# A change to a kernel

A Trainium2 kernel in raw Bass. Each change is traced through the code before it is run; then its result is given, and at the end why.

## The inputs

The reference program's inputs, by name, type and shape:

~~~text
x: float32 [3125, 256]
src: int32 [53125]
dst: int32 [53125]
edge_attr_10: float32 [53125, 10]
edge_attr_4: float32 [53125, 4]
L0_gnn_Wq: float32 [256, 256]
L0_gnn_bq: float32 [256]
L0_gnn_Wk: float32 [256, 256]
L0_gnn_bk: float32 [256]
L0_gnn_Wv: float32 [256, 256]
L0_gnn_bv: float32 [256]
L0_gnn_Ws: float32 [256, 256]
L0_gnn_bs: float32 [256]
L0_mix_Wqkv: float32 [1536, 256]
L0_mix_Wout: float32 [256, 512]
L0_mix_bout: float32 [256]
L0_ffn_gate_w: float32 [256, 8]
L0_ffn_gate_b: float32 [8]
L0_ffn_w1: float32 [8, 256, 1024]
L0_ffn_b1: float32 [8, 1024]
L0_ffn_w2: float32 [8, 1024, 256]
L0_ffn_b2: float32 [8, 256]
L1_gnn_w_00_0: float32 [64, 64]
L1_gnn_w_11_0: float32 [64, 64]
L1_gnn_w_01_1: float32 [64, 64]
L1_gnn_w_10_1: float32 [64, 64]
L1_gnn_fc_w1: float32 [10, 64]
L1_gnn_fc_w2: float32 [64, 1]
L1_mix_Wq: float32 [256, 256]
L1_mix_bq: float32 [256]
L1_mix_Wk: float32 [256, 256]
L1_mix_bk: float32 [256]
L1_mix_Wv: float32 [256, 256]
L1_mix_bv: float32 [256]
L1_mix_Wfc: float32 [256, 256]
L1_mix_bfc: float32 [256]
L1_ffn_W_gat: float32 [256, 16]
L1_ffn_att_src: float32 [4, 4]
L1_ffn_att_dst: float32 [4, 4]
L1_ffn_b_gat: float32 [16]
L1_ffn_ln_gamma: float32 [16]
L1_ffn_ln_beta: float32 [16]
L1_ffn_W1: float32 [4, 256, 512]
L1_ffn_b1: float32 [4, 512]
L1_ffn_W2: float32 [4, 512, 256]
L1_ffn_b2: float32 [4, 256]
L1_ffn_edge_index: int32 [2, 32768]
~~~

## The kernel

This version passes the check below. Parts that the changes do not touch are left out, as marked.

~~~python
import itertools
from contextlib import ExitStack
import concourse.bass as bass
from concourse import mybir
from concourse.bass import ds
F32 = mybir.dt.float32
I32 = mybir.dt.int32
BF = mybir.dt.bfloat16
ALU = mybir.AluOpType
ACT = mybir.ActivationFunctionType
AX = mybir.AxisListType
P = 128
N = 3125
D = 256
NB = (N + P - 1) // P
# ... lines 16 to 21 left out
NONODE = NPAD
E1 = 53125
C1 = (E1 + P - 1) // P
U = 8
# ... lines 26 to 28 left out
EG = 32768
CG = EG // P
C2 = (CG + NB + U - 1) // U * U
T2 = C2 + NB - 1
# ... lines 33 to 47 left out
    def __init__(self, eng, sem, base=0):
        self.eng, self.sem, self.base, self.n = eng, sem, base, 0
# ... lines 50 to 65 left out
    def sem(self, name):
        sem = self.nc.alloc_semaphore(name)
        Scope.used.append(sem)
        return sem
# ... lines 70 to 123 left out
class Steps:
    def __init__(self, nc, s, k, name, pairs, chunks, groups, e):
        self.nc, self.k, self.pairs, self.chunks, self.groups, self.e = nc, k, pairs, chunks, groups, e
# ... lines 127 to 150 left out
        self.flagged, self.blocked, self.loaded, self.cmp_done, self.spread, self.ready, self.got, self.chain, self.flipped, self.bdone = (
            s.sem(name + x) for x in ("flagged", "blocked", "loaded", "cmp_done", "spread", "ready", "got", "chain", "flipped", "bdone"))
    def load(self, sp):
        sp.dma_start(self.last_i[:, :], self.pairs[P:self.chunks * P + 1:P, 0:1].rearrange("c b -> b c"),
# ... lines 155 to 172 left out
    def store_flags(self, sp):
        e = self.e
        if e.flags_tab is not None:
            sp.wait_ge(self.flagged, 2)
            for j, x in enumerate((self.starts, self.ends)):
# ... lines 178 to 184 left out
    def flip(self, pe):
        pe.wait_ge(self.cmp_done, 2)
        for j, x in enumerate((self.rel_t, self.from_node)):
# ... lines 188 to 190 left out
    def gather(self, pool):
        windows = self.pairs.rearrange("a b -> (a b)").rearrange("(c w) -> c w", w=2 * P)
# ... lines 193 to 215 left out
    def cuts_end(self, dve):
        v, k, c, cut, groups, chunks = self.nc.vector, self.k, self.c, self.cut, self.groups, self.chunks
        c.link(v.tensor_reduce(cut[:, 0], self.below[:, :, :], AX.X, ALU.add))
# ... lines 219 to 242 left out
    def mark_flags(self, dve, j):
# ... lines 244 to 248 left out
        if self.e.flags_tab is not None:
            v.tensor_reduce(self.link[:, j], flags[:, :, :], AX.X, ALU.min).then_inc(self.flagged, 1)
# ... lines 251 to 255 left out
    def settle_rows(self, dve):
        v, c, e, groups = self.nc.vector, self.c, self.e, self.groups
        dve.wait_ge(self.flipped, 2)
        for j, x in enumerate((e.rel, e.src)):
# ... lines 260 to 273 left out
def segment_softmax(nc, k, name, groups, heads, score, valid, starts, ends, scale, x1, xnT):
    J = groups * heads // 4
    with Scope(nc) as s:
# ... lines 277 to 290 left out
        chain, turned, masked, summed, across, carried, back, final, expd, gone = (
            s.sem(name + q) for q in ("chain", "turned", "masked", "summed", "across", "carried", "back", "final", "expd", "gone"))
        with nc.Block(no_gpsimd_drain=True) as block:
            @block.tensor
            def _(pe):
# ... lines 296 to 304 left out
                for way in range(2):
                    pe.wait_ge(summed, way + 1)
# ... lines 307 to 334 left out
            def _(dve):
# ... lines 336 to 358 left out
                for way, (out, flags, data) in enumerate(((f, starts, x), (b, ends, f))):
# ... lines 360 to 362 left out
                    c.link(v.tensor_reduce(rst1[:, :], flags[:, :, :], AX.X, ALU.min))
                    v.tensor_copy(edge_rst[:, :, :], wide(rst1[:, :].unsqueeze(2), [P, groups, heads])).then_inc(summed, 1)
# ... lines 365 to 392 left out
class LayerStats:
# ... lines 394 to 397 left out
        self.noted, self.chain, self.inverse, self.rooted = (s.sem(name + q) for q in ("noted", "chain", "inverse", "rooted"))
    def block(self, b):
        self.nc.vector.bn_stats(self.parts[:, b, :], self.k.X[:, b, :]).then_inc(self.noted, 1)
# ... lines 401 to 404 left out
        parts, t, chain, inverse, rooted = self.parts, self.t, self.chain, self.inverse, self.rooted
# ... lines 406 to 425 left out
class Loads:
    def __init__(self, nc, s, k, pj, a):
# ... lines 428 to 433 left out
        loads = [(pj.Wqkv[:, :, j * D:(j + 1) * D], a["L0_gnn_" + w].rearrange("(c p) f -> p c f", p=P))
                 for j, w in enumerate(("Wq", "Wk", "Wv"))]
        loads += [(k.Ws[:, :, :], a["L0_gnn_Ws"].rearrange("(c p) f -> p c f", p=P))]
        loads += [(pj.bias_qkv[:, j * D:(j + 1) * D], a["L0_gnn_" + w].rearrange("(a f) -> a f", a=1))
                  for j, w in enumerate(("bq", "bk", "bv"))]
# ... lines 439 to 446 left out
        loads += [(self.fc[t][:, :, :], a["L1_mix_" + w].rearrange("(j p) c -> p j c", p=P)) for t, w in enumerate(("Wk", "Wv", "Wfc"))]
        loads += [(k.bias1[:, j * D:(j + 1) * D], a["L1_mix_" + w].rearrange("(a f) -> a f", a=1))
                  for j, w in enumerate(("bk", "bv", "bfc"))]
# ... lines 450 to 452 left out
        with nc.Block(no_gpsimd_drain=True) as block:
            @block.sync
            def _(sp):
                for g in range(NB // B5):
                    lo, hi = g * B5, min(g * B5 + B5, NB - 1)
                    sp.dma_start(k.X[:, lo:hi, :], a["x"][lo * P:hi * P, :].rearrange("(b p) d -> p b d", p=P)).then_inc(got_x[g], 16)
                sp.wait_ge(cleared, 1)
                sp.dma_start(k.X[0:LAST, NB - 1, :], a["x"][(NB - 1) * P:N, :]).then_inc(got_x[NB // B5 - 1], 16)
            @block.scalar
            def _(act):
                for to, of in loads:
                    act.dma_start(to, of, allow_slow_non_contiguous=True).then_inc(got_w, 16)
                for j, w in enumerate(("att_src", "att_dst")):
                    act.dma_start(k.gat_rows[:, j * 16:(j + 1) * 16],
                                 a["L1_ffn_" + w].rearrange("h e -> (h e)").rearrange("(a f) -> a f", a=1)).then_inc(got_w, 16)
                for j, w in enumerate(("b_gat", "ln_gamma", "ln_beta")):
# ... lines 469 to 471 left out
            def _(dve):
                nc.vector.memset(k.X[:, NB - 1, :], 0.0).then_inc(cleared, 1)
def turn_weights(nc, k, pj, ld, stats):
    with Scope(nc) as s:
# ... lines 476 to 481 left out
        with nc.Block(no_gpsimd_drain=True) as block:
            @block.tensor
            def _(pe):
                pe.wait_ge(ld.got_w, ld.count)
                for j, (x, _y) in enumerate(jobs):
# ... lines 487 to 490 left out
            def _(dve):
# ... lines 492 to 495 left out
                for j, (_x, y) in enumerate(jobs):
# ... lines 497 to 500 left out
def normed_block(nc, k, act, b, slot, sem):
    nc.scalar.activation(slot, k.X[:, ds(b, 1), :].rearrange("p b d -> p (b d)"), ACT.Identity,
                         bias=k.shift[:, ds(b, 1)], scale=k.rstd[:, ds(b, 1)]).then_inc(sem, 1)
AT_COUNT, AT_CUTS, AT_MARK = 1, 5, 11
def project0(nc, k, pj, q_parts, kv_tab, pairs, e):
    PER = 5
    LASTT = NB // B5 - 1
    with Scope(nc) as s:
# ... lines 509 to 524 left out
        normed, turned, kept, ab_done, ab_used, m_done, squared, k_kept, heads, chain, zeroed, centred, dotted = (
            s.sem("p0_" + q) for q in ("normed", "turned", "kept", "ab_done", "ab_used", "m_done", "squared", "k_kept", "heads",
                                       "chain", "zeroed", "centred", "dotted"))
# ... lines 528 to 531 left out
        steps = Steps(nc, s, k, "s1_", pairs, C1, G1, e)
        K8 = MH // 2
        with nc.Block(no_gpsimd_drain=True) as block:
# ... lines 535 to 644 left out
            def _(dve):
# ... lines 646 to 657 left out
                c.link(v.tensor_reduce(mean[:, :, :], heads_of, AX.X, ALU.add))
# ... lines 659 to 664 left out
                def turn(i, first=False, last=False):
                    c = Chain(dve, chain, i * (PER * B5))
                    for j in range(B5):
                        b = i * B5 + j
                        if not first:
# ... lines 670 to 677 left out
                        c.link(v.tensor_reduce(st[:, 0], sq[:, :, :], AX.X, ALU.add))
# ... lines 679 to 705 left out
                turn(0, first=True)
# ... lines 707 to 757 left out
def attention(nc, k, e, q_parts, kv_tab, acc):
# ... lines 759 to 764 left out
    with Scope(nc) as s:
# ... lines 766 to 795 left out
        (cleared, away, hotted, built, firsted, asked, multiplied, reduced, scored, turned, chain, cornered, crossed, linked, spread, maxed,
         fell, faded, squared, spanned, rescaled, returned, diffed, exped, weighted, summed, added) = (
            s.sem("at_" + q) for q in (
                "cleared", "away", "hotted", "built", "firsted", "asked", "multiplied", "reduced", "scored", "turned", "chain", "cornered",
                "crossed", "linked", "spread", "maxed", "fell", "faded", "squared", "spanned", "rescaled", "returned", "diffed", "exped",
                "weighted", "summed", "added"))
# ... lines 802 to 806 left out
        with nc.Block(no_gpsimd_drain=True) as block:
            @block.gpsimd
            def _(pool):
# ... lines 810 to 817 left out
                for t in range(T1):
                    if t >= RING * Q4 and t % B16 == 1:
                        weigh((t - RING * Q4) // B16)
                    if t >= RING * Q4:
                        pool.wait_ge(summed, t - RING * Q4 + 1)
# ... lines 823 to 853 left out
            def _(act):
# ... lines 855 to 868 left out
                def first(j):
# ... lines 870 to 875 left out
                def edge_hot(hh):
                    if hh >= halves:
                        return
                    if hh:
                        act.wait_ge(built, hh)
# ... lines 881 to 884 left out
                    if hh >= NEDGE:
                        act.wait_ge(summed, (hh - NEDGE + 1) * Q4)
                    a(hot_e[:, hh % NEDGE], away_e[:, :, :], ACT.Relu, bias=k.ones[:, 0:1], scale=-1.0).then_inc(built, 1)
# ... lines 888 to 892 left out
                for j in range(batches):
# ... lines 894 to 897 left out
                    for x, hh in enumerate(halves_of(j)):
                        act.wait_ge(got[hh % RING], 16 * Q4 * (hh // RING + 1))
                        a(kv[:, slot(hh), 2 * D:W + D], below[:, x * Q4:(x + 1) * Q4, :], ACT.Exp, scale=SCALE).then_inc(exped, 1)
                    first(j + 1)
# ... lines 902 to 910 left out
            def _(pe):
# ... lines 912 to 930 left out
                def attend(j, *xs):
                    for x in xs:
# ... lines 933 to 935 left out
                        if p >= 2:
                            pe.wait_ge(added, p - 1)
                        nc.tensor.matmul(ps_a[p % 2][:, 1, 0:W], nothing[:, 0:P], nothing[:, :], start=True, stop=False, skip_group_check=True)
                        pe.wait_ge(built, p // 2 + 1)
# ... lines 940 to 943 left out
                        for u in range(2):
# ... lines 945 to 951 left out
                            nc.tensor.matmul(to, hot_e[:, t // Q4 % NEDGE, t % Q4, :], kv[:, t % (RING * Q4), D:2 * D + H1],
                                             start=(u == 0), stop=(u == 1), skip_group_check=True).then_inc(summed, 1)
# ... lines 954 to 989 left out
            def _(dve):
# ... lines 991 to 1006 left out
                def reduce(S, x):
# ... lines 1008 to 1011 left out
                    v.tensor_reduce(score[:, hh // 4 % 2, x * Q4:(x + 1) * Q4, :],
                                    kv[:, slot(hh), 0:D].rearrange("p u (h d) -> p u h d", d=HD), AX.X, ALU.add).then_inc(reduced, 1)
# ... lines 1014 to 1021 left out
                def add(j, x):
# ... lines 1023 to 1025 left out
                    dve.wait_ge(summed, 2 * p + 2)
                    if p:
                        dve.wait_ge(added, p)
                    to = acc[:, ds(base[p // Q4][p % Q4], 2), :]
                    v.tensor_tensor(to, to, ps_a[p % 2][:, :, 0:W], ALU.add).then_inc(added, 1)
                def rescale(j):
# ... lines 1032 to 1036 left out
                    dve.wait_ge(added, j * U)
# ... lines 1038 to 1051 left out
                for j in range(batches + 1):
# ... lines 1053 to 1093 left out
                    if not last:
# ... lines 1095 to 1105 left out
                        c.link(v.tensor_reduce(enter[:, :], pick[:, :, :], AX.X, ALU.add))
# ... lines 1107 to 1118 left out
                dve.wait_ge(added, duos)
def combine0(nc, k, acc, stats):
    with Scope(nc) as s:
# ... lines 1122 to 1128 left out
        normed, turned, kept, done, chain = (s.sem("c0_" + q) for q in ("normed", "turned", "kept", "done", "chain"))
        HD = D // H1
        with nc.Block(no_gpsimd_drain=True) as block:
# ... lines 1132 to 1138 left out
            def _(pool):
                pool.wait_ge(ready, 1)
                for b in range(NB):
                    pool.wait_ge(normed, b + 1)
                    xb = k.X[:, b, :]
# ... lines 1144 to 1169 left out
            def _(dve):
# ... lines 1171 to 1180 left out
                def turn(i, last=False):
                    c = Chain(dve, chain, i * (3 * B5) + 2)
                    for j in range(B5):
                        b = i * B5 + j
                        xb = k.X[:, ds(b, 1), :].rearrange("p a d -> p (a d)")
# ... lines 1186 to 1220 left out
def experts0(nc, k, a, x0, buf, out_buf, pairs, pair, place_i):
# ... lines 1222 to 1224 left out
    with Scope(nc) as s:
# ... lines 1226 to 1236 left out
        scatter = Scatter(s, "x0_sc_", SORT_SCATTER, RETURN_SCATTER)
        NL = 4 + len(TC)
        with nc.Block(no_gpsimd_drain=True) as block:
            @block.sync
            def _(sp):
                for i in range(0, NE // 2):
                    for j in range(2):
                        e = i * 2 + j
                        sp.wait_ge(used, e + 1)
                        for c, (o, n) in enumerate(TC):
# ... lines 1247 to 1262 left out
            def _(pool):
                scatter.run(nc, k, pool, pairs, pair, place_i, pace=pace)
            @block.tensor
            def _(pe):
                pe.sem_inc(used, 2)
                def turn_rows(i, e, j):
                    pe.wait_ge(got[j], i * (16 * NL) + 16 * NL)
                    pe.wait_ge(kept, e + 1)
                    for c in range(KC):
                        for q, (o, n) in enumerate(TC):
                            ins = nc.tensor.transpose(ps_t[c][:, o:o + n], rows[0:n, j, q, c * P:(c + 1) * P], k.ident[0:n, 0:n])
                    ins.then_inc(turned, 1)
                def expert(i, j, last=False):
# ... lines 1276 to 1286 left out
                    for q, (o, n) in enumerate(TC):
# ... lines 1288 to 1301 left out
            def _(act):
                act.sem_inc(h_kept, 2)
                for i in range(0, NE // 2):
                    for j in range(2):
# ... lines 1306 to 1310 left out
                        for q, (o, n) in enumerate(TC):
# ... lines 1312 to 1315 left out
            def _(dve):
# ... lines 1317 to 1323 left out
                def turn(i, first=False, last=False):
                    for j in range(2):
# ... lines 1326 to 1328 left out
                        if not first:
                            dve.wait_ge(out[j], i * (16 * len(TC)))
                        for q, (o, n) in enumerate(TC):
# ... lines 1332 to 1334 left out
                turn(0, first=True)
# ... lines 1336 to 1338 left out
def return0(nc, k, out_buf, slot_i, factor, ef, angular, stats, pairs, pair, place_i, x0):
    with Scope(nc) as s:
# ... lines 1341 to 1344 left out
        chain, cleared, added = s.sem("re_chain"), s.sem("re_cleared"), s.sem("re_added")
# ... lines 1346 to 1348 left out
        scatter = Scatter(s, "re_sc_", RETURN_SCATTER, GRAM_SCATTER)
        with nc.Block(no_gpsimd_drain=True) as block:
# ... lines 1351 to 1365 left out
            def _(pool):
# ... lines 1367 to 1373 left out
                scatter.run(nc, k, pool, pairs, pair, place_i)
                ef.angles(pool, angular)
            @block.vector
            def _(dve):
# ... lines 1378 to 1383 left out
                for g in range(NB // B5):
                    yg, zg = y[:, g * B5:(g + 1) * B5, :], z[:, g * B5:(g + 1) * B5, :]
                    xg = k.X[:, g * B5:(g + 1) * B5, :]
# ... lines 1387 to 1400 left out
RETURN_SCATTER = C2 // U - 8
GRAM_SCATTER = RETURN_SCATTER + 2
MIX_SCATTER = GRAM_SCATTER + 4
def sort_and_route(nc, k, edge_index, pairs, pair, place_i, buf, slot_i, factor, ef, x0):
    turns = C2 // U
# ... lines 1406 to 1409 left out
    with Scope(nc) as s:
# ... lines 1411 to 1417 left out
        given = work[:, 0:4 * CG].bitcast(I32).rearrange("p (a c) -> p a c", a=2)
        digit_i = work[:, 0:4 * C2].bitcast(I32).rearrange("p (a c) -> p a c", a=2)
        loop = s.sb("so_loop", [P, 2, NB])
        digit = s.sb("so_digit", [P, 2, C2], BF)
        count_h = s.sb("so_count_h", [P, P], BF)
        later = x0.space
        assert later.shape[1] == C2 // U - 2 * LENT
        def lo(i):
            return early[i // LENT][:, i % LENT] if i < 2 * LENT else later[:, i - 2 * LENT]
        hi = s.sb("so_hi", [P, C2, NH], BF)
        upto = s.sb("so_upto", [P, C2, NH])
        not_before = s.sb("so_not_before", [P, P])
        flag = s.sb("so_flag", [P, NH, 2 * U])
        last = s.sb("so_last", [P, NH, 2 * U])
# ... lines 1432 to 1438 left out
        scatter = Scatter(s, "so_sc_", 0, SORT_SCATTER)
# ... lines 1440 to 1458 left out
        got, iotas, chain, cleared, high, hot, counted, kept, tabled, summed, based = (
            s.sem("so_" + q) for q in ("got", "iotas", "chain", "cleared", "high", "hot", "counted", "kept", "tabled", "summed", "based"))
        turned, lowered, alike, ordered, begun, rounded, split, found, picked, ended, placed = (
            s.sem("so_" + q) for q in ("turned", "lowered", "alike", "ordered", "begun", "rounded", "split", "found", "picked", "ended",
# ... lines 1463 to 1467 left out
            s.sem("r0_" + q) for q in ("asked", "exped", "chosen", "ranked", "routed", "zeroed", "emptied", "ready"))
        gone = [s.sem(f"r0_gone{x}") for x in range(XR)]
        ps_in, ps_all = (ps_t[q].rearrange("p u d -> p (u d)")[:, 0:NB * NE] for q in range(2))
        def looked(h):
            return ps_g[h][:, 0:2 * U * NH].rearrange("p (u a n) -> p u a n", u=U, a=2)
        with nc.Block(no_gpsimd_drain=True) as block:
            @block.sync
            def _(sp):
                sp.dma_start(given[:, 0, :], dst_v).then_inc(got, 16)
                sp.dma_start(given[:, 1, :], src_v).then_inc(got, 16)
                sp.wait_ge(zeroed, 1)
                sp.dma_start(buf[0:SLOTS, :].rearrange("s d -> (s d)").rearrange("(p m r) -> p m r", p=P, r=run),
                             wide(sent_rows[:, 0:2, :].rearrange("p x d -> p (x d)")[:, 0:run].unsqueeze(1),
                                  [P, per_part // run, run])).then_inc(emptied, 16)
# ... lines 1482 to 1488 stand in the diff
                ef.load(sp, 0, ef.AHEAD)
                per = KC * FE * 2 // (U * P)
                for load, first in ((x0.load1, 2 * LENT), (x0.load2, 2 * LENT + 2 * per)):
                    for e in range(2):
                        sp.wait_ge(turned, 2 * (first + (e + 1) * per))
                        load(sp, e)
            @block.gpsimd
            def _(pool):
                nc.gpsimd.memset(edge[:, 0], -1).then_inc(iotas, 1)
                nc.gpsimd.memset(edge[:, 1], NONODE).then_inc(iotas, 1)
                nc.gpsimd.memset(flag[:, :, 1:2 * U], 1.0).then_inc(cleared, 1)
                nc.gpsimd.memset(flag[:, :, 0:1], 0.0).then_inc(cleared, 1)
                pool.wait_ge(iotas, 2)
                pool.wait_ge(cleared, 2)
                pool.wait_ge(routed, 1)
                pool.wait_ge(emptied, 16)
                columns = scatter.turns * U
                def upto_turn(i):
                    return i if i <= NB else NB + (i - NB) * (columns - NB) // (turns - NB)
                for i in range(turns):
# ... lines 1509 to 1514 left out
                    for c in range(upto_turn(i), upto_turn(i + 1)):
                        if c >= 2 * U and c % U == 0:
                            pool.wait_ge(scatter.sent[c // U % 2], 16 * U * (c // U // 2))
                        pool.wait_ge(placed, max(c // U + 1, i))
                        scatter.one(nc, pairs, pair, place_i, c // U, c)
                for h in range(2):
                    pool.wait_ge(scatter.sent[h], 16 * U * (scatter.turns // 2))
# ... lines 1522 to 1524 left out
            def _(pe):
# ... lines 1526 to 1541 left out
                for i in range(turns):
                    pe.wait_ge(high, i // HP + 1)
# ... lines 1544 to 1594 left out
                nc.tensor.matmul(ps_b[:, 1, :], k.ones[:, :], tot[:, 0], start=True, stop=True).then_inc(summed, 1)
# ... lines 1596 to 1609 left out
            def _(act):
# ... lines 1611 to 1614 left out
                        normed_block(nc, k, act, i, xn[:, i % 2, :], normed)
                    if 1 <= i <= NB:
                        act.wait_ge(turned_x, i)
                        if i >= 3:
                            act.wait_ge(done, i - 2)
                        nc.scalar.activation(xT[:, (i - 1) % 2], ps_t[(i - 1) % 2][:, 0:KC, :], ACT.Copy).then_inc(kept_x, 1)
                    act.wait_ge(counted, i + 1)
                    nc.scalar.activation(upto[:, i * U:(i + 1) * U, :].rearrange("p u n -> p (u n)"), ps_c[i % 2], ACT.Copy).then_inc(kept, 1)
                act.wait_ge(asked, 1)
                nc.scalar.activation(rt[:, 1], rt[:, 0], ACT.Exp).then_inc(exped, 1)
                def row(b):
                    if b >= NB:
                        return
                    if b >= XR:
# ... lines 1629 to 1635 stand in the diff
                    h = i % 2
                    for q in range(2):
                        act.wait_ge(turned, 2 * i + q + 1)
                        if i >= 2:
                            act.wait_ge(sought, 2 * i - 3 + q)
                        nc.scalar.activation(lo_t[:, h, q * (U // 2):(q + 1) * (U // 2), :], ps_t[q][:, :, :], ACT.Copy).then_inc(lowered, 1)
                def round_start(i):
                    h = i % 2
                    act.wait_ge(begun, i + 1)
                    if i >= 2:
                        act.wait_ge(sought, 2 * i - 2)
                    nc.scalar.activation(part[:, h, :, 0, :], start[:, h], ACT.Copy).then_inc(rounded, 1)
                round_start(0)
                for i in range(turns):
# ... lines 1650 to 1654 left out
            def _(dve):
# ... lines 1656 to 1660 left out
                v.tensor_copy(pair[:, 0:CG, 0], given[:, 0, :])
                v.tensor_copy(pair[:, 0:CG, 1], given[:, 1, :])
                v.memset(pair[:, CG:C2, 0], NONODE)
                c.link(v.memset(pair[:, CG:C2, 1], 0))
# ... lines 1665 to 1669 left out
                v.tensor_copy(pair[:, CG:CG + NB, 0], loop[:, 1, :])
                c.link(v.tensor_copy(pair[:, CG:CG + NB, 1], loop[:, 0, :]))
                c.link(v.tensor_scalar(digit_i[:, 0, :], pair[:, :, 0], P - 1, None, ALU.bitwise_and))
                c.link(v.tensor_scalar(digit_i[:, 1, :], pair[:, :, 0], 7, None, ALU.arith_shift_right))
# ... lines 1674 to 1678 left out
                for i in range(turns):
                    if i % HP == 0:
                        v.tensor_tensor(hi[:, i * U:(i + HP) * U, :], wide(count_h[:, 0:NH].unsqueeze(1), [P, HP * U, NH]),
                                        wide(digit[:, 1, i * U:(i + HP) * U].unsqueeze(2), [P, HP * U, NH]), ALU.is_equal).then_inc(high, 1)
# ... lines 1683 to 1690 left out
                c.link(v.tensor_reduce(rr[:, 0], logits[:, :, :], AX.X, ALU.max))
                v.tensor_tensor(rt[:, 0], logits[:, :, :], wide(rr[:, 0].unsqueeze(2), S), ALU.subtract).then_inc(asked, 1)
                dve.wait_ge(exped, 1)
                v.tensor_reduce(rr[:, 1], rt[:, 1], AX.X, ALU.add)
                c.link(v.tensor_reduce(rr[:, 2], rt[:, 1], AX.X, ALU.max))
# ... lines 1696 to 1699 left out
                c.link(v.tensor_reduce(rr[:, 4], rt[:, 2], AX.X, ALU.min))
# ... lines 1701 to 1709 left out
                c.link(v.tensor_reduce(rr[:, 5], rt[:, 5], AX.X, ALU.add))
# ... lines 1711 to 1730 left out
                dve.wait_ge(summed, 1)
# ... lines 1732 to 1752 left out
                def finish(i):
# ... lines 1754 to 1759 left out
                    v.tensor_reduce(place[:, :], pick[:, :, :, :].rearrange("p u a n -> p u (a n)"), AX.X, ALU.add).then_inc(reduced, 1)
                    dve.wait_ge(reduced, i + 1)
                    v.tensor_copy(place_i[:, i * U:(i + 1) * U], place[:, :]).then_inc(placed, 1)
                begin(0)
                begin(1)
                divide(0)
                for i in range(turns):
                    order(i)
                    if i + 1 < turns:
                        divide(i + 1)
                    if i >= 1:
                        finish(i - 1)
                    if i + 2 < turns:
                        begin(i + 2)
# ... lines 1774 to 1783 stand in the diff
            in_=pair[:, c, :], in_offset=None).then_inc(self.sent[i % 2], 16)
    def run(self, nc, k, pool, pairs, pair, place_i, pace=None):
# ... lines 1786 to 1799 stand in the diff
    LOADS = C1 * P // LD
    AHEAD = 4
    def __init__(self, nc, s, a, attr, emb, e, scale):
        Q, W2, T = self.Q, self.W2, self.TILES
        assert C1 * P % self.LD == 0 and T * 32 == P and 10 * W2 <= 32
        self.nc, self.a, self.e, self.scale, self.emb_loads = nc, a, e, scale, emb
        self.emb_space = s.sb("ef_emb", [P, 2, 2 * Q])
        self.emb = self.emb_space[:, :, :].rearrange("p a (b q) -> p (a b) q", q=Q)
        self.w1 = s.sb("ef_w1", [P, 64 * W2])
        self.w2 = s.sb("ef_w2", [64 * W2, 32])
        self.h = s.sb("ef_h", [64 * W2, T, Q])
        self.rad_space = s.sb("ef_rad", [P, 2, 2 * Q])
        self.rad = self.rad_space[:, :, 0:Q]
        self.rad_tab = nc.dram_tensor("edge_radial", [C1, P], F32, kind="Internal").ap()
        self.rad_loads = self.rad_tab.rearrange("c e -> (c e)").rearrange("(l t a q) -> l t a q", t=T, a=W2, q=Q)
# ... lines 1815 to 1830 left out
    def load(self, sp, first, last):
        for x in range(first, last):
# ... lines 1833 to 1887 left out
def gram1(nc, k, x_tab, sums, e, ef, angular, factor, acc, pairs, pair, place_i):
    with Scope(nc) as s:
# ... lines 1890 to 1899 left out
        laid, summed, faced_row = (s.sem("g1_" + q) for q in ("laid", "summed", "faced_row"))
        out = [s.sem(f"g1_out{j}") for j in range(B5)]
        scatter = Scatter(s, "g1_sc_", GRAM_SCATTER, MIX_SCATTER)
        with nc.Block(no_gpsimd_drain=True) as block:
# ... lines 1904 to 1911 left out
            def _(pool):
# ... lines 1913 to 1916 left out
                scatter.run(nc, k, pool, pairs, pair, place_i)
# ... lines 1918 to 1926 left out
            def _(pe):
# ... lines 1928 to 1945 left out
                pe.wait_ge(summed, 1)
# ... lines 1947 to 1950 left out
            def _(dve):
# ... lines 1952 to 1980 left out
                ins.then_inc(summed, 1)
# ... lines 1982 to 1986 left out
def mixer_matrix1(nc, k, sums, G, g_bias, pairs, pair, place_i):
    HD = 32
    with Scope(nc) as s:
# ... lines 1990 to 1997 left out
        scatter = Scatter(s, "m1x_sc_", MIX_SCATTER, C2 // U)
        wkT, wvT, wfcT = k.fcT
        bk, bv, bfc = (k.bias1[:, j * D:(j + 1) * D] for j in range(3))
        with nc.Block(no_gpsimd_drain=True) as block:
            @block.gpsimd
            def _(pool):
                scatter.run(nc, k, pool, pairs, pair, place_i)
# ... lines 2005 to 2055 left out
                v.tensor_copy(g_bias[:, :], ps[2][0:1, 0:D]).then_inc(step, 1)
                dve.wait_ge(step, 5)
def convolve(nc, k, e, x_tab, factor, acc):
    turns = T1 // U
    M = 64
    RT = 4
    with Scope(nc) as s:
        xg = s.sb("cv_x", [P, RT, U, D])
        hot = s.sb("cv_hot", [P, 2, U, P])
        msg = s.sb("cv_msg", [P, 2, U, 512])
        s1w = s.sb("cv_s1w", [P, U, 3, M])
        R = 4
        ps = [s.ps(f"cv_ps{u}", [P, 512]) for u in range(R)]
        held = s.ps("cv_factors", [P, G1 * P, 4])
# ... lines 2070 to 2076 stand in the diff
            def _(pool):
                for i in range(turns):
                    for u in range(U):
                        t = i * U + u
                        if i >= RT:
                            pool.wait_ge(freed, i - RT + 1)
                            pool.wait_ge(scaled, t - RT * U + 1)
                        nc.gpsimd.indirect_dma_start(
                            out=xg[:, i % RT, u, :], out_offset=None, in_=x_tab,
                            in_offset=bass.IndirectOffsetOnAxis(ap=e.src[:, t:t + 1], axis=0)).then_inc(got[i % RT], 16)
            @block.tensor
            def _(pe):
                for i in range(turns):
                    pe.wait_ge(built, i + 1)
                    for u in range(U):
                        t = i * U + u
                        pe.wait_ge(scaled, t + 1)
                        if t >= R:
                            pe.wait_ge(added, 2 * (t - R) + 2)
                        nc.tensor.matmul(ps[u % R][:, :], hot[:, i % 2, u, :], msg[:, i % 2, u, :], start=True, stop=True).then_inc(summed, 1)
            @block.scalar
            def _(act):
                for i in range(turns):
                    h = i % 2
                    act.wait_ge(got[i % RT], 16 * U * (i // RT + 1))
                    for u in range(U):
                        t = i * U + u
                        if i >= 2:
                            act.wait_ge(summed, t - 2 * U + 1)
# ... lines 2106 to 2109 left out
                        ins.then_inc(scaled, 1)
            @block.vector
            def _(dve):
                v = nc.vector
                S = [P, U, 3, M]
                def build(i):
                    if i >= turns:
                        return blocks_of(nc, mybir.EngineType.DVE, e, i - 1)
                    h = i % 2
                    v.tensor_tensor(hot[:, h], wide(counted.unsqueeze(1), [P, U, P]),
                                    wide(e.rel[:, i * U:(i + 1) * U].unsqueeze(2), [P, U, P]), ALU.is_equal)
                    dve.wait_ge(got[i % RT], 16 * U * (i // RT + 1))
                    if i:
                        dve.wait_ge(built, i)
                    weights = wide(held[:, i * U:(i + 1) * U, 1:4].unsqueeze(3), S)
                    v.tensor_tensor(s1w[:, :, :, :], xg[:, i % RT, :, M:D].rearrange("p u (m i) -> p u m i", m=3), weights,
                                    ALU.mult).then_inc(freed, 1)
# ... lines 2127 to 2135 stand in the diff
                        t = i * U + u
                        dve.wait_ge(summed, t + 1)
                        for n in range(2):
                            if t:
                                dve.wait_ge(added, 2 * t + n - 1)
                            row = acc[:, ds(b, 1), n * D:(n + 1) * D].rearrange("p a w -> p (a w)")
                            v.tensor_tensor(row, row, ps[u % R][:, n * D:(n + 1) * D], ALU.add).then_inc(added, 1)
                v.tensor_copy(held[:, 0:T1, :], factor[:, 0:T1, :]).then_inc(kept, 1)
                v.tensor_copy(counted, k.count_row[:, 0:P]).then_inc(kept, 1)
                dve.wait_ge(kept, 2)
                build(0)
                for i in range(turns):
                    blocks = build(i + 1)
                    add(i, blocks)
                dve.wait_ge(added, 2 * T1)
def combine1(nc, k, a, acc, G, g_bias, e2, pairs2, stats):
    M = 64
    with Scope(nc) as s:
# ... lines 2154 to 2162 left out
        got, cleared, wready, normed, turned, kept, done, chain = (
            s.sem("c1_" + q) for q in ("got", "cleared", "wready", "normed", "turned", "kept", "done", "chain"))
        st = Steps(nc, s, k, "s2_", pairs2, C2, G2, e2)
        names = ("L1_gnn_w_00_0", "L1_gnn_w_10_1", "L1_gnn_w_01_1", "L1_gnn_w_11_0")
        with nc.Block(no_gpsimd_drain=True) as block:
            @block.sync
            def _(sp):
                for j, n in enumerate(names):
# ... lines 2171 to 2184 left out
            def _(pool):
                pool.wait_ge(ready, 1)
                for b in range(NB):
                    pool.wait_ge(normed, b + 1)
                    xb = k.X[:, b, :]
# ... lines 2190 to 2227 left out
            def _(dve):
# ... lines 2229 to 2250 left out
                def turn(i, last=False):
                    for j in range(B5):
                        b = i * B5 + j
                        xb = k.X[:, ds(b, 1), :].rearrange("p a d -> p (a d)")
# ... lines 2255 to 2276 left out
def gate_rows(nc, k, h_tab, d_parts, xnT, row_cols, x1):
    with Scope(nc) as s:
# ... lines 2279 to 2286 left out
        normed, turned, kept, done, ready, chain, spread = (
            s.sem("gr_" + q) for q in ("normed", "turned", "kept", "done", "ready", "chain", "spread"))
        out = [s.sem(f"gr_out{j}") for j in range(B5)]
        PER = 4
        with nc.Block(no_gpsimd_drain=True) as block:
# ... lines 2292 to 2330 left out
            def _(dve):
# ... lines 2332 to 2340 left out
                def turn(i, first=False, last=False):
                    c = Chain(dve, chain, i * (PER * B5) + 1)
                    for j in range(B5):
# ... lines 2344 to 2346 left out
                        if not first:
# ... lines 2348 to 2352 left out
                        c.link(v.tensor_reduce(h[:, j, 16:24], pr[:, :, :].rearrange("p a (h e) -> p (a h) e", e=NX), AX.X, ALU.add))
# ... lines 2354 to 2357 left out
                turn(0, first=True)
# ... lines 2359 to 2432 left out
def gate_scores(nc, k, e, h_tab, d_parts, rows, score, x1, xnT, y_tab):
    turns = T2 // U
    RT = 4
    with Scope(nc) as s:
# ... lines 2437 to 2446 left out
        freed, spread, hotted, asked, chain, took = (
            s.sem("gs_" + q) for q in ("freed", "spread", "hotted", "asked", "chain", "took"))
# ... lines 2449 to 2453 left out
        with nc.Block(no_gpsimd_drain=True) as block:
            @block.gpsimd
            def _(pool):
                for i in range(turns):
                    if i >= RT:
                        pool.wait_ge(freed, i - RT + 1)
# ... lines 2460 to 2489 left out
            def _(pe):
# ... lines 2491 to 2500 left out
                def fetch(i):
# ... lines 2502 to 2504 left out
                    if i >= 2:
                        pe.wait_ge(freed, i - 1)
                    for u, b in enumerate(blocks_of(nc, mybir.EngineType.PE, e, i)):
# ... lines 2508 to 2517 left out
            def _(dve):
# ... lines 2519 to 2526 left out
                def add(i):
# ... lines 2528 to 2532 left out
                    v.tensor_reduce(as_dst[:, :, :], ps_d[i % 2][:, 0:U * 3 * H2].rearrange("p (u n h) -> p u h n", n=3, h=H2), AX.X, ALU.add).then_inc(chain, 1)
                    dve.wait_ge(chain, i * 3 + 1)
                    v.tensor_tensor(t[:, :, :], hg[:, g, :, 16:GW], as_dst[:, :, :], ALU.add).then_inc(chain, 1)
                    v.tensor_copy(rows[:, i * U:(i + 1) * U, :], hg[:, g, :, 0:16]).then_inc(freed, 1)
# ... lines 2537 to 2559 left out
                dve.wait_ge(freed, turns)
def gate_sums(nc, k, e, rows, weight, acc, x1, xnT):
    W = 16 + H2
    W3 = 64
    turns = T2 // U
# ... lines 2565 to 2572 left out
    with Scope(nc) as s:
# ... lines 2574 to 2578 left out
        zeroed, cut, left, built, summed, kept, chain = (
            s.sem("gu_" + q) for q in ("zeroed", "cut", "left", "built", "summed", "kept", "chain"))
        def units(i):
            return range(round(PER * i), round(PER * (i + 1)))
        with nc.Block(no_gpsimd_drain=True) as block:
            @block.tensor
            def _(pe):
# ... lines 2586 to 2595 left out
                for i in range(turns):
                    blocks = blocks_of(nc, mybir.EngineType.PE, e, i)
                    pe.wait_ge(cut, 3 * (i // CT) + 3)
                    pe.wait_ge(built, i + 1)
                    for u, b in enumerate(blocks):
# ... lines 2601 to 2603 left out
                    ins.then_inc(summed, 1)
# ... lines 2605 to 2607 left out
            def _(act):
                def slice_off(c, n):
                    act.wait_ge(left, 3 * c + n + 1)
                    if c >= 2 and n == 0:
                        act.wait_ge(summed, (c - 1) * CT)
# ... lines 2613 to 2623 left out
            def _(dve):
# ... lines 2625 to 2636 left out
                def build(i):
                    if i >= turns:
                        return
                    if i >= 4:
                        dve.wait_ge(summed, i - 3)
                    v.tensor_tensor(hot[:, i % 4], wide(k.count_row[:, 0:P].unsqueeze(1), [P, U, P]),
                                    wide(e.rel[:, i * U:(i + 1) * U].unsqueeze(2), [P, U, P]), ALU.is_equal).then_inc(built, 1)
# ... lines 2644 to 2665 left out
                dve.wait_ge(summed, turns)
                c.link(v.tensor_reduce(acc[:, :, :], ps.rearrange("p q w -> p (q w)")[:, 0:NB * W3].rearrange("p (b n) -> p b n", n=W3)[:, :, 0:3 * W].rearrange(
                    "p b (n w) -> p b w n", n=3), AX.X, ALU.add))
                dve.wait_ge(run.y_taken, SUMS * NX)
RING1 = 8
def top_two(nc, k, acc, row_cols, gates, y, back, y_tab):
    with Scope(nc) as s:
# ... lines 2673 to 2676 left out
        chain, ask, ans = s.sem("tt_chain"), s.sem("tt_ask"), s.sem("tt_ans")
        with nc.Block(no_gpsimd_drain=True) as block:
# ... lines 2679 to 2689 left out
            def _(dve):
# ... lines 2691 to 2699 left out
                c.link(v.tensor_reduce(r[:, 0], t[:, 0], AX.X, ALU.add))
# ... lines 2701 to 2703 left out
                c.link(v.tensor_reduce(r[:, 1], t[:, 1], AX.X, ALU.add))
# ... lines 2705 to 2710 left out
                c.link(v.tensor_reduce(q[:, 2], t[:, 0].rearrange("p b (h e) -> p b e h", e=NX), AX.X, ALU.add))
                c.link(v.tensor_scalar(q[:, 2], q[:, 2], 1.0 / H2, None, ALU.mult))
                count = wide(k.count_row[:, 0:NX].unsqueeze(1), S4)
                def first_best(score, best, hot, tmp):
                    c.link(v.tensor_reduce(best, score, AX.X, ALU.max))
                    c.link(v.tensor_tensor(tmp, score, wide(best.unsqueeze(2), S4), ALU.is_lt))
                    c.link(v.scalar_tensor_tensor(out=tmp, in0=tmp, scalar=100.0, in1=count, op0=ALU.mult, op1=ALU.add))
                    c.link(v.tensor_reduce(r[:, 8], tmp, AX.X, ALU.min))
# ... lines 2719 to 2730 left out
def experts1(nc, k, x1, y, back, y_tab, gates, out):
# ... lines 2732 to 2735 left out
    with Scope(nc) as s:
        diag = s.sb("x1_diag", [P, DR, NX, P])
        ps = [s.ps(f"x1_mix{j}", [P, 512]) for j in range(DR)]
        added, stored, scaled, mixed = (s.sem("x1_" + q) for q in ("added", "stored", "scaled", "mixed"))
        def rows_of(b):
            return x1.late[:, b - EARLY] if b >= EARLY else y[:, b % RING1]
        with nc.Block(no_gpsimd_drain=True) as block:
            @block.sync
            def _(sp):
                for x, b in enumerate(order):
                    sp.wait_ge(added, done[x])
                    n = LAST if b == NB - 1 else P
                    sp.dma_start(out[b * P:b * P + n, :], k.X[0:n, b, :]).then_inc(stored, 16)
# ... lines 2749 to 2753 left out
            def _(act):
                for q, x in enumerate(by_pe):
# ... lines 2756 to 2759 left out
                    ins.then_inc(scaled, 1)
            @block.tensor
            def _(pe):
                for q, x in enumerate(by_pe):
# ... lines 2764 to 2766 left out
                    pe.wait_ge(scaled, q + 1)
                    if q >= DR:
                        pe.wait_ge(added, done[by_pe[q - DR]])
# ... lines 2770 to 2773 left out
            def _(dve):
                v = nc.vector
                for x, b in enumerate(order):
                    if x in by_pe:
                        q = by_pe.index(x)
                        dve.wait_ge(mixed, q + 1)
                        v.tensor_tensor(k.X[:, b, :], k.X[:, b, :], ps[q % DR][:, 0:D], ALU.add).then_inc(added, 1)
# ... lines 2781 to 2783 left out
                    for e in range(NX):
                        if e:
                            dve.wait_ge(added, done[x] - NX + e)
                        v.scalar_tensor_tensor(out=k.X[:, b, :], in0=rows_of(b)[:, e, :], scalar=gates[:, b, e:e + 1], in1=k.X[:, b, :],
                                               op0=ALU.mult, op1=ALU.add).then_inc(added, 1)
class Kept:
    def __init__(self, s):
# ... lines 2791 to 2805 left out
        self.X = s.sb("X", [P, NB, D])
# ... lines 2807 to 2845 left out
def program(nc, a, out):
    with Scope(nc) as s:
# ... lines 2848 to 2855 left out
        pairs2 = dram("pairs2", [(C2 + 1) * P, 2], I32)
        make_constants(nc, k)
        with Scope(nc) as g:
            e1 = Graph(g, "e1_", G1, streamed=True)
            with Scope(nc) as t:
                q_parts = t.sb("q_parts", [P, NB, 3, D], BF)
                with Scope(nc) as t2:
# ... lines 2863 to 2868 left out
                    project0(nc, k, pj, q_parts, kv_tab, a["pairs"], e1)
# ... lines 2870 to 2877 left out
            with Scope(nc) as side:
                angular = side.sb("ef_angular", [P, G1, P, 4])
                pair = side.sb("gating_pair", [P, C2, 2], I32)
                place_i = side.sb("gating_place", [P, C2], I32)
                with Scope(nc) as t:
# ... lines 2883 to 2886 left out
                    sort_and_route(nc, k, a["L1_ffn_edge_index"], pairs2, pair, place_i, slots, slot_i, factor, ef, x0)
                    experts0(nc, k, a, x0, slots, slots_out, pairs2, pair, place_i)
                    stats = LayerStats(nc, t, k, "n2_")
                    return0(nc, k, slots_out, slot_i, factor, ef, angular, stats, pairs2, pair, place_i, x0)
                    stats.finish()
                recycle_semaphores(nc)
                with Scope(nc) as t:
# ... lines 2894 to 2896 left out
                    with Scope(nc) as t2:
                        factors = t2.sb("factors", [P, G1 * P, 4])
                        with Scope(nc) as t3:
                            sums = t3.sb("sums", [P, 3, D + 1])
                            gram1(nc, k, x_tab, sums, e1, ef, angular, factors, acc, pairs2, pair, place_i)
                            mixer_matrix1(nc, k, sums, G, g_bias, pairs2, pair, place_i)
# ... lines 2903 to 2932 left out
def kernel(**inputs):
# ... lines 2934 to 2938 left out
    pairs = np.full(((C1 + 1) * P, 2), NONODE, dst.dtype)
    pairs[:, 1] = 0
    pairs[0, 0] = -1
    pairs[1:E1 + 1, 0] = dst
    pairs[1:E1 + 1, 1] = src
    arrays["pairs"] = pairs
# ... lines 2945 to 2960 left out
~~~

## The check

Each version is built for the chip and then run in the instruction-level simulator with its race detector on. The run must end, and the outputs must be finite and agree with the reference within bounds. A version can fail by a data race, a semaphore race, a deadlock, NaN or inf, wrong values, a read of memory that it has not written, or a refusal by the build. The simulator fills memory that was never written with NaN and refuses most reads of bytes that still belong to an earlier tile.

## Change 1, to the kernel above

~~~diff
--- before.py
+++ after.py
@@ -1482,7 +1482,10 @@
                 sp.wait_ge(iotas, 2)
                 sp.dma_start(pairs[0:1, :], edge[0:1, 0, 0, :]).then_inc(ended, 16)
                 sp.dma_start(pairs[C2 * P + 1:(C2 + 1) * P, :].rearrange("(a r) b -> a r b", a=1), edge[:, 1, 0:P - 1, :]).then_inc(ended, 16)
-                sp.wait_ge(ended, 32)
+                sp.wait_ge(high, 1)
+                sp.dma_start(pairs[Scatter.FILLED * P + 1:C2 * P + 1, :].rearrange("(c p) b -> p c b", p=P),
+                             pair[:, Scatter.FILLED:C2, :]).then_inc(ended, 16)
+                sp.wait_ge(ended, 48)
                 sp.wait_ge(emptied, 16)
                 ef.weights(sp)
                 sp.wait_ge(turned, 4 * LENT)
@@ -1629,7 +1632,7 @@
                         act.wait_ge(gone[b % XR], 16 * (b // XR))
                     normed_block(nc, k, act, b, sent_rows[:, b % XR, :], ready)
                 act.wait_ge(emptied, 16)
-                act.wait_ge(ended, 32)
+                act.wait_ge(ended, 48)
                 row(0)
                 row(1)
                 def lower(i):
@@ -1774,10 +1777,13 @@
                 finish(turns - 1)
                 dve.wait_ge(placed, turns)
 class Scatter:
+    FILLED = CG + NB
     def __init__(self, s, name, first, last):
         self.first, self.turns = first, last - first
         assert self.turns % 2 == 0
         self.sent = [s.sem(name + f"sent{h}") for h in range(2)]
+    def columns(self, i):
+        return range((self.first + i) * U, min((self.first + i + 1) * U, self.FILLED))
     def one(self, nc, pairs, pair, place_i, i, c):
         nc.gpsimd.indirect_dma_start(
             out=pairs, out_offset=bass.IndirectOffsetOnAxis(ap=place_i[:, c:c + 1], axis=0),
@@ -1786,14 +1792,13 @@
         for i in range(self.turns):
             if i >= 2:
                 pool.wait_ge(self.sent[i % 2], 16 * U * (i // 2))
-            for u in range(U):
-                c = (self.first + i) * U + u
+            for u, c in enumerate(self.columns(i)):
                 if pace is not None:
                     for sem, count in pace(i * U + u):
                         pool.wait_ge(sem, count)
                 self.one(nc, pairs, pair, place_i, i, c)
         for h in range(2):
-            pool.wait_ge(self.sent[h], 16 * U * (self.turns // 2))
+            pool.wait_ge(self.sent[h], 16 * sum(len(self.columns(i)) for i in range(h, self.turns, 2)))
 class EdgeRadial:
     Q, W2, TILES, HB = 512, 2, 4, 6
     LD = Q * W2 * TILES
@@ -2070,7 +2075,7 @@
         counted = held[:, T1 + U:T1 + U + P // 4, :].rearrange("p t m -> p (t m)")
         assert T1 + U + P // 4 <= G1 * P
         kept = s.sem("cv_kept")
-        freed, built, chain, summed, added, scaled = (s.sem("cv_" + q) for q in ("freed", "built", "chain", "summed", "added", "scaled"))
+        freed, built, summed, added, scaled = (s.sem("cv_" + q) for q in ("freed", "built", "summed", "added", "scaled"))
         got = [s.sem(f"cv_got{h}") for h in range(RT)]
         with nc.Block(no_gpsimd_drain=True) as block:
             @block.gpsimd
@@ -2127,9 +2132,7 @@
                     blocks = blocks_of(nc, mybir.EngineType.DVE, e, i - 1) if i else None
                     last = msg[:, h, :, D + 3 * M:512]
                     dve.wait_ge(freed, i + 1)
-                    v.tensor_tensor(last, s1w[:, :, 0, :], s1w[:, :, 1, :], ALU.add).then_inc(chain, 1)
-                    dve.wait_ge(chain, i + 1)
-                    v.tensor_tensor(last, last, s1w[:, :, 2, :], ALU.add).then_inc(built, 1)
+                    v.tensor_reduce(last, s1w[:, :, :, :].rearrange("p u m i -> p u i m"), AX.X, ALU.add).then_inc(built, 1)
                     return blocks
                 def add(i, blocks):
                     for u, b in enumerate(blocks):
~~~

### Trace

1. Hunks in order.
   - Hunk 1 (SP, `sort_and_route`): adds a wait on `high`, a DMA from `pair[:, FILLED:C2, :]` to DRAM `pairs`, and raises the wait on `ended` from 32 to 48.
   - Hunk 2 (ACT): the wait on `ended` goes from 32 to 48.
   - Hunk 3 (`Scatter`): adds `FILLED = CG + NB` and `columns(i)`, which stops at `FILLED`.
   - Hunk 4 (`Scatter.run`): loops over `columns(i)`; the closing wait sums the real column counts.
   - Hunk 5 (`convolve`): drops the semaphore `chain`.
   - Hunk 6 (DVE `build`): two adds over `s1w` become one `tensor_reduce` into `msg[:, h, :, 448:512]`.

2. Constants. NB = 25, CG = 256, C2 = (256 + 25 + 7) // 8 * 8 = 288, turns = 36, FILLED = 281. Seven columns, 281 to 287, are no longer scattered. `RETURN_SCATTER` = 28, `GRAM_SCATTER` = 30, `MIX_SCATTER` = 34, end 36.

3. Which scatter loses columns? Only the mixer's, with first = 34 and two turns. `columns(0)` is 272..279, eight columns. `columns(1)` is `range(280, min(288, 281))`, one column. The closing waits are `sent[0]` at 16*8 = 128 and `sent[1]` at 16*1 = 16, exactly what is issued. The `i >= 2` wait is never reached there. All other scatters end at turn 34 or earlier, column 272, so each turn has 8 columns and the sum equals the old `16 * U * (self.turns // 2)`. For `experts0`, `pace(i * U + u)` receives the same arguments, since `enumerate` counts 0..7. The sort's own Pool loop uses `scatter.turns * U` and `one`, which are unchanged. No wait is left short of increments.

4. Does the fill write the rows that the skipped scatters would have written? The destination is rows 281*128+1 = 35969 through 288*128 = 36864, which is 896 rows; the source is [128, 7, 2], also 896 pairs. The existing writes to row 0 and to `C2 * P + 1` onward leave rows 1..36864 for sorted pairs, so places are one-based. Real entries number 32768 + 3125 = 35893, and the 25 loop columns hold 3200 entries, 75 of them padding. Thus everything from columns 0..280 makes 35968 entries, filling rows 1..35968 if padding columns sort last. Their key is `NONODE`, written by `v.memset(pair[:, CG:C2, 0], NONODE)`, with 0 as the second value. The loop copies overwrite only CG..CG+24 = 256..280, so columns 281..287 keep that constant pair.

5. Could loop padding sort after them? Were its key NONODE too, column order would place column 280 before 281, provided ties go by column; a key between 3125 and 3199 would also come before NPAD if NPAD is 3200. The lines that form `loop` and the tie order are left out. The 896 filled entries are all alike, so their order among themselves does not matter. Nothing printed contradicts the split at 35968.

6. Is `pair` written before SP reads it? The DVE memset of plane 1 is linked; the plane 0 memset stands before it on the same queue. Then `digit_i` is computed from `pair[:, :, 0]` with `c.link`, and the first `high` increment is on the `is_equal` that reads `digit`, after those links. The Trainium skill's PSUM page gives the VectorE queue as strict FIFO, but the Vector page warns that this alone does not make a dependent read safe. Here the dependence does not rest on FIFO alone: plane 1 carries a link of its own, and the plane 0 memset stands before that linked memset on the same queue. The later increment therefore follows both completions. `high` has one incrementing engine, and `high >= 1` is met by its first trip, i = 0. No printed line writes `pair` afterwards.

7. Can the new wait form a cycle? SP has already issued both `given` DMAs, which feed `got`, and has waited for `zeroed` and `iotas`, as before. DVE reaches its first `high` inside `for i in range(turns)` at i = 0, before the `dve.wait_ge(exped, 1)` of the routing part and before anything printed that uses `ef` or `x0` loads. ACT asks for `ended` only after its counting loop and the Exp. Pool's `iotas` memsets come first in its stream. DVE's lines 1674 to 1678 are left out, but the work SP now holds back at this point is `ef.weights` and later loads, which belong to other consumers. No cycle appears.

8. Is `ended` sound at 48? Three DMAs each add 16, and the two printed waits both ask for all 48. The DMA page of the Trainium skill says that only the full count means all data landed, and that partial sums of several DMAs mislead; 48 is the full total, so no subset can meet it. A wait for 32 elsewhere, while all three DMAs can be in flight, would be a semaphore race, yet none is printed.

9. Is the fill ordered against Pool's scatters into `pairs`? By row numbers the scatters write 1..35968 and the fill 35969 upward, which are disjoint. If the detector treats an indirect destination as the whole table, order is needed. ACT waits for `ended` at 48 before `row(0)`, whose activation increments `ready`. Pool's lines 1509 to 1514, where `ready` would be awaited, are left out. The printed rows are disjoint in any case, and later blocks' scatters come after this block, whose SP waits for 48.

10. Is the DMA legal? The SBUF side has partition in dim 0, then c step 2 and b step 1, staying inside `pair`'s row of 576 elements: the last is 287*2+1 = 575. The DRAM side `(c p) b -> p c b` has a contiguous last dim of two int32, 8 bytes. The descriptors are small, which the skill calls slow and not wrong: 128 partitions give 16 engines, 56 runs each, far below 65,535. `pairs2` is I32 and so is `pair`, so no cast occurs on SP's queue.

11. Convolve reduce. `s1w` is [P, 8, 3, 64]; `"p u m i -> p u i m"` gives [P, 8, 64, 3] with steps 192, 1, 64. `AX.X` folds the 3, giving [P, 8, 64]. `last` is columns 256 + 192 = 448 to 512, so 64 wide: the shapes agree. The sum of three in order equals (a + b) + c. `s1w` and `msg` are declared without the `BF` that bfloat16 tiles carry, so a low-precision refusal has no printed cause. Partition is dim 0 and both operands are in SBUF.

12. Orders around the reduce. Its read follows `dve.wait_ge(freed, i + 1)`, which the `s1w` product increments. The next overwrite of `s1w`, in build(i + 1), waits for `built` at i + 1, now incremented by the reduce itself. `built` still rises once per turn: 1 after i = 0, 2 after i = 1, and `turns` at the end. PE's `built >= i + 1` also covers `hot`: build's `hot` operation is earlier on DVE, and the reduce issues behind it in FIFO.

13. Overwrite of `msg[:, h]` while PE reads? build(2) runs after `add(0)`, whose last wait on `summed` is `summed >= 8`, all of turn 0. A middle trip, build(10), follows add(8) with `summed >= 72`. The last, build(turns - 1), follows add(turns - 3). The slot is free each time. ACT writes other columns of `msg` and increments `scaled`, which PE awaits separately.

14. Is `chain` still used in `convolve`? Its only printed increment and wait were both removed together. Lines 2106 to 2109 belong to ACT and are followed by `ins.then_inc(scaled, 1)`. No dangling name is seen.

15. Weighing: no fault follows from the printed lines. The riskiest new access is SP's read of `pair[:, 281:288, :]` with its write into `pairs`. Its source is closed by `sp.wait_ge(high, 1)` and its completion by `ended` at 48. The residual risks are a hidden 32 wait on `ended`, the unseen tie order of padding, and the unseen Pool wait of step 9. The forecast is a pass.

Verdict before the run: it passes the check (chance of passing: 87 in 100).

### Result

The version passed the check. It also gave the right result on a Trainium2 chip.

## Why change 1 passed

A near version failed with a semaphore race:

~~~text
SemaphoreRace: Activation (I-28619) waits for semaphore $138 so_ended >= 32, which can be met by SP (I-25936) (incremented it to 16), SP (I-25937) (incremented it to 32) and also by SP (I-25937) (incremented it to 32), SP (I-25939) (incremented it to 48): on hardware the wait may pass after either.
~~~

From that version to this one:

~~~diff
--- before.py
+++ after.py
@@ -1633,5 +1633,5 @@
                     normed_block(nc, k, act, b, sent_rows[:, b % XR, :], ready)
                 act.wait_ge(emptied, 16)
-                act.wait_ge(ended, 32)
+                act.wait_ge(ended, 48)
                 row(0)
                 row(1)
~~~

The place most easily broken was the wait on `ended`. The change adds a third DMA with `.then_inc(ended, 16)` on SP, so the semaphore now totals 48, and it has two printed waiters: SP itself and ACT.

ACT's line `act.wait_ge(ended, 48)` keeps it right: 48 is the full total, so no subset of the three DMAs can meet it. The near version differs only there, with `act.wait_ge(ended, 32)`. Its message names `so_ended >= 32`, met by SP I-25936 and I-25937, or by I-25937 and I-25939. I-25939 is likely the added fill. With three DMAs in flight on one semaphore, 32 no longer says which two have finished. Before the change only two DMAs fed it, so 32 was the total and the old wait was sound.

The rule comes from the message, and the Trainium skill's DMA page supports it: completion is not FIFO per issuing engine, and DMAs sharing a semaphore can fill each other's count.

The rest holds by count: 7 columns of 128 give 896 filled rows, 35969 to 36864, disjoint from the scattered rows provided columns 281 to 287 sort last, and `sent` ends at 128 and 16 in the last scatter.

The trace in hindsight. Step 8 decided it: three increments of 16, and both printed waits ask for 48. The near run confirms its remark that a wait for 32 would race.

Step 6 holds as written: the memset of plane 1, `c.link(v.memset(pair[:, CG:C2, 1], 0))`, carries a link of its own and covers columns 281 to 287, and both loop copies precede the first increment of `high`, so no printed line writes `pair` after it.

Steps 5, 7 and 9 left doubts on omitted lines: padding order, DVE lines before `high`, and Pool's wait. The pass settles them for this run.

To carry over. When a DMA is added to a semaphore that earlier DMAs already feed, find every engine's wait on that semaphore and raise each one meant to follow them all to the new full total.
